# A change to a kernel

A Trainium2 kernel in raw Bass. Each change is traced through the code before it is run; then its result is given, and at the end why.

## The inputs

From the reference program:

~~~python
kernel_name = 'mk_decoder_preln_d2_seqx_r4_0a6ac5'
~~~

The reference program's inputs, by name, type and shape:

~~~text
x: float32 [8, 512, 256]
ctx_1024: float32 [8, 64, 256]
mask_BxSxS2_ff0: float32 [8, 512, 64]
L0_attn_w_attn: float32 [768, 256]
L0_attn_w_proj: float32 [256, 256]
L0_xattn_wq: float32 [256, 256]
L0_xattn_bq: float32 [256]
L0_xattn_wk: float32 [256, 256]
L0_xattn_bk: float32 [256]
L0_xattn_wv: float32 [256, 256]
L0_xattn_bv: float32 [256]
L0_xattn_wo: float32 [256, 256]
L0_xattn_bo: float32 [256]
L0_ffn_w_router: float32 [256]
L0_ffn_W_qkv: float32 [768, 256]
L0_ffn_W_out: float32 [256, 256]
L0_ffn_g1: float32 [256]
L0_ffn_g2: float32 [256]
L0_ffn_W1: float32 [682, 256]
L0_ffn_W2: float32 [682, 256]
L0_ffn_W3: float32 [256, 682]
L1_attn_qkv_w: float32 [768, 256]
L1_attn_proj_w: float32 [256, 256]
L1_attn_proj_b: float32 [256]
L1_attn_q_norm_w: float32 [16]
L1_attn_k_norm_w: float32 [16]
L1_xattn_WQ_w: float32 [256, 256]
L1_xattn_WQ_b: float32 [256]
L1_xattn_WK_w: float32 [256, 256]
L1_xattn_WK_b: float32 [256]
L1_xattn_WV_w: float32 [256, 256]
L1_xattn_WV_b: float32 [256]
L1_xattn_WO_w: float32 [256, 256]
L1_xattn_WO_b: float32 [256]
L1_ffn_w_up: float32 [8, 1024, 256]
L1_ffn_w_down: float32 [8, 256, 1024]
L1_ffn_b_up: float32 [8, 1024]
L1_ffn_b_down: float32 [8, 256]
L1_ffn_w_router: float32 [8, 256]
~~~

## The kernel

This version passes the check below. Parts that the changes do not touch are left out, as marked.

~~~python
from contextlib import ExitStack
import numpy as np
import concourse.bass as bass
from concourse import mybir
F32 = mybir.dt.float32
BF16 = mybir.dt.bfloat16
I32 = mybir.dt.int32
U32 = mybir.dt.uint32
ALU = mybir.AluOpType
ACT = mybir.ActivationFunctionType
AX = mybir.AxisListType.X
P = 128
B, S, D, H = 8, 512, 256, 16
HD = D // H
TT = S // P
KD = D // P
NG, GH = 4, 4
# ... lines 18 to 62 left out
def self_attention(nc, c, name, w_qk, w_v, w_o, causal, norm_weights=None, x_in=None, out_bias=None):
    norm = norm_weights is not None
    made = []
    N = B * NG
# ... lines 67 to 70 left out
    PROBS = 3 if causal else 2
    with ExitStack() as ctx:
# ... lines 73 to 100 left out
        if causal:
# ... lines 102 to 132 left out
        score_full, exp_done, later_cleared, pv_done = sem("score_full"), sem("exp_done"), sem("later_cleared"), sem("pv_done")
# ... lines 134 to 142 left out
        def width(j):
            return S - P * j if causal else S
        def maximum_of(i):
            return (i % GH, TT - 1 - i // GH) if causal else (i // TT, i % TT)
        def chunk(b, g, j):
            n = 4 * b + g
            work = []
            if j == MT_STEP and n + 1 < N:
                work.append(("mt", n + 1))
            if j == 1 and n == N - 1:
# ... lines 153 to 173 left out
        closing = [("ot", N - 1), ("ob", B - 1, 1), ("e", B - 1, 0), ("e", B - 1, 1)]
# ... lines 175 to 179 left out
        def bank_read(what, *of):
            if what == "mt":
                return shift_copied, of[0] + 1
            if what == "ot":
                return last_divided, of[0] - (N - 2) + 1
# ... lines 185 to 189 left out
        with nc.Block() as block:
# ... lines 191 to 253 left out
                        out_load(b - 1, 1)
                    if more:
                        store(b + 1, 0)
                        stack(b + 1, 0)
                    out_store(4 * b)
                    place_shift(4 * b + 2)
                    if more:
                        store(b + 1, 1)
                        stack(b + 1, 1)
                    out_store(4 * b + 1)
                    place_shift(4 * b + 3)
                    out_load(b, 0)
                    if more:
                        stack(b + 1, 2)
                        out_store(4 * b + 2)
                        place_shift(4 * b + 4)
                        stack(b + 1, 3)
            @block.gpsimd
            def _(pool):
                def inverse_deviation(b):
                    pool.wait_ge(ln_aggr, TT * b + TT)
                    wait(pool, ln_done, TT * b)
                    pool.tensor_scalar(var_eps[:], mean_var[:, :, 1], 1e-5, None, ALU.add).then_inc(ln_eps, 1)
                    pool.wait_ge(ln_eps, b + 1)
                    pool.tensor_tensor(rstd[:], var_eps[:], c.minus_half[:, 0:TT], ALU.pow).then_inc(ln_rstd, 1)
                def add_bias(b):
                    if norm:
                        pool.wait_ge(ln_done, TT * b + TT)
                        pool.tensor_tensor(c.x[:, b], c.x[:, b], bias[:].unsqueeze(1).to_broadcast([P, TT, D]), ALU.add).then_inc(x_biased, 1)
                def square(b, i):
                    pool.wait_ge(qk_copied, 4 * b + i + 1)
                    wait(pool, ss_full, 4 * b + i - 1)
                    pool.tensor_tensor(squares[:, i % 2], qk_raw[:, i], qk_raw[:, i], ALU.mult).then_inc(sq_done, 1)
                def scale_rows(b, i):
                    pool.wait_ge(ss_rstd, 4 * b + i + 1)
                    wait(pool, rest_done, 4 * (b - 1) + i + 1)
                    pool.tensor_tensor(qk[:, i], qk_raw[:, i], r_rms[:, i % 2], ALU.mult).then_inc(qk_normed, 1)
                def third_part(b, i):
                    pool.wait_ge(part1_cut, 4 * b + i + 1)
                    pool.tensor_tensor(parts[:, i, 2], rest[:, i], parts[:, i, 1], ALU.subtract).then_inc(part2_cut, 1)
                def clear_later(n, j):
                    u = 4 * n + j
                    pool.wait_ge(exp_done, 4 * u + 4)
                    square_now = probs[:, GH * (u % PROBS):GH * (u % PROBS) + GH, 0:P]
                    pool.affine_select(out=square_now, in_=square_now, compare_op=ALU.is_ge, fill=0.0, base=0,
                                       pattern=[[0, GH], [1, P]], channel_multiplier=-1).then_inc(later_cleared, 1)
                def cut_shift(n):
                    now, p = n % 2, shift_parts[:, n % 2]
                    pool.wait_ge(max_read, 16 * n + 16)
                    wait(pool, mt_full, n - 1)
                    pool.tensor_copy(p[:, :, 0], neg_max[:, now]).then_inc(shift_cut, 1)
                    pool.wait_ge(shift_cut, 4 * n + 1)
                    pool.tensor_tensor(shift_rest[:, now], neg_max[:, now], p[:, :, 0], ALU.subtract).then_inc(shift_cut, 1)
                    pool.wait_ge(shift_cut, 4 * n + 2)
                    pool.tensor_copy(p[:, :, 1], shift_rest[:, now]).then_inc(shift_cut, 1)
                    pool.wait_ge(shift_cut, 4 * n + 3)
                    pool.tensor_tensor(p[:, :, 2], shift_rest[:, now], p[:, :, 1], ALU.subtract).then_inc(shift_cut, 1)
                if norm:
                    pool.memset(rms_eps[:], 1e-6).then_inc(eps_ready, 1)
                    inverse_deviation(0)
                    pool.wait_ge(gains_loaded, 32)
                    pool.tensor_scalar(gains[:, 0:1], gains[:, 0:1], HD ** -0.5, None, ALU.mult).then_inc(scaled, 1)
                else:
                    pool.wait_ge(qk_loaded, 16)
                    pool.tensor_scalar(wqk[:, :, 0:D], wqk[:, :, 0:D], HD ** -0.5, None, ALU.mult).then_inc(scaled, 1)
                    inverse_deviation(0)
                inverse_deviation(1)
                pool.memset(values[:, :, :, :, HD:], 1.0).then_inc(ones_ready, 1)
                pool.wait_ge(ones_ready, 1)
                pool.memset(k_stack[SHIFT:KROWS], 1.0).then_inc(ones_ready, 1)
                pool.wait_ge(ones_ready, 2)
                if causal:
                    pool.memset(later[:, 0:S - P], 0.0).then_inc(later_ready, 1)
                    pool.tensor_copy(later[:, S - P:S], c.causal_qk[:]).then_inc(later_ready, 1)
                for i in ITEMS:
                    third_part(0, i)
                cut_shift(0)
                if norm:
                    pool.wait_ge(bias_loaded, 16)
                    add_bias(0)
                    square(1, 0)
                    square(1, 1)
                if causal:
                    for n in range(N):
                        b, g = n // NG, n % NG
                        if n + 1 < N:
                            cut_shift(n + 1)
                        for j in range(TT):
                            clear_later(n, j)
                            if b + 1 < B and g < 2 and j in (1, 2):
                                third_part(b + 1, 2 * g + j - 1)
                            if b + 2 < B and (g, j) == (1, 0):
                                inverse_deviation(b + 2)
                else:
                    for b in range(B):
                        cut_shift(4 * b + 1)
                        if b + 1 < B:
                            if norm:
                                scale_rows(b + 1, 0)
                                scale_rows(b + 1, 1)
                            third_part(b + 1, 0)
                            if norm:
                                square(b + 1, 2)
                            third_part(b + 1, 1)
                            if norm:
                                square(b + 1, 3)
                        cut_shift(4 * b + 2)
                        if b + 1 < B:
                            if norm:
                                scale_rows(b + 1, 2)
                                scale_rows(b + 1, 3)
                            if b + 2 < B:
                                inverse_deviation(b + 2)
                            third_part(b + 1, 2)
                            third_part(b + 1, 3)
                            add_bias(b + 1)
                        cut_shift(4 * b + 3)
                        if b + 1 < B:
                            cut_shift(4 * b + 4)
                        if norm and b + 2 < B:
                            square(b + 2, 0)
                            square(b + 2, 1)
            @block.scalar
            def _(act):
                act.preload_act_table_set("natural_log_exp_and_others")
                act.wait_ge(scaled, 1)
                if norm:
                    act.wait_ge(eps_ready, 1)
                def transposed(b, k):
                    act.wait_ge(xt_full, 2 * b + k + 1)
                    wait(act, v_full, 2 * b)
                    act.activation(xnT[:, k], general[:, bank("xt", b, k)], ACT.Copy).then_inc(xt_copied, 1)
                def projected(b, i):
                    if norm:
                        act.wait_ge(qk_full, 4 * b + i + 1)
                        wait(act, qk_normed, 4 * (b - 1) + i + 1)
                        act.activation(qk_raw[:, i], general[:, bank("p", b, i)], ACT.Copy).then_inc(qk_copied, 1)
                    else:
                        first_part(b, i)
                def mean_square(b, i):
                    act.wait_ge(ss_full, 4 * b + i + 1)
                    wait(act, qk_normed, 4 * b + i - 1)
                    act.activation(log_ms[:, i % 2], general[:, bank("s", b, i)], ACT.Ln, bias=rms_eps[:], scale=1.0 / HD).then_inc(ss_log, 1)
                    act.wait_ge(ss_log, 4 * b + i + 1)
                    act.activation(r_rms[:, i % 2], log_ms[:, i % 2], ACT.Exp, scale=-0.5).then_inc(ss_rstd, 1)
                def first_part(b, i):
                    wait(act, parts_stored[i // 2], 32 * b)
                    if norm:
                        act.wait_ge(qk_normed, 4 * b + i + 1)
                        act.activation(parts[:, i, 0], qk[:, i], ACT.Copy, scale=gains[:, i % 2:i % 2 + 1]).then_inc(part0_cut, 1)
                    else:
                        act.wait_ge(qk_full, 4 * b + i + 1)
                        act.activation(parts[:, i, 0], general[:, bank("p", b, i)], ACT.Copy).then_inc(part0_cut, 1)
                def second_part(b, i):
                    act.wait_ge(rest_done, 4 * b + i + 1)
                    act.activation(parts[:, i, 1], rest[:, i], ACT.Copy).then_inc(part1_cut, 1)
                def copy_shift(n):
                    act.wait_ge(mt_full, n + 1)
                    wait(act, shift_placed[(n - 2) % NG], 48 * ((n - 2) // NG) + 48 if n >= 2 else 0)
                    act.activation(shift[:, n % 2], general[0:3 * GH, bank("mt", n)], ACT.Copy).then_inc(shift_copied, 1)
                def copy_out(n):
                    act.wait_ge(pv_done, 4 * n + 4)
                    wait(act, out_stored[n % 2], 16 * (n // 2))
                    act.activation(o_raw[:, n % 2], out_ps[:], ACT.Copy).then_inc(o_copied, 1)
                def inverted(b, half):
                    act.wait_ge(out_loaded[half], 32 * b + 32)
                    act.activation(sums[:, half], sums[:, half], ACT.Ln).then_inc(sums_logged, 1)
                    act.wait_ge(sums_logged, 2 * b + half + 1)
                    act.activation(sums[:, half], sums[:, half], ACT.Exp, scale=-1.0).then_inc(sums_inverted, 1)
                def exponentials(n, i):
                    j, h = i // GH, i % GH
                    w = width(j)
                    act.wait_ge(score_full, 16 * n + i + 1)
                    if h == 0:
                        wait(act, pv_done, 4 * n + j - PROBS + 1)
                    act.activation(probs[:, GH * ((4 * n + j) % PROBS) + h, 0:w], score_ps[:, (16 * n + i) % 3, 0:w], ACT.Exp).then_inc(exp_done, 1)
# ... lines 430 to 437 stand in the diff
                            mean_square(b + 1, 1) if norm else projected(b + 1, 2)
                        if (g, j) == (0, 2) and more and norm:
                            projected(b + 1, 2)
                        if (g, j) == (0, 3) and more:
                            projected(b + 1, 3)
                        if norm and more and (g, j) in ((1, 0), (1, 1)):
                            mean_square(b + 1, 2 + j)
                        if (g, j) == (1, 2) and b >= 1:
                            inverted(b - 1, 1)
                        if (g, j) == (2, 3) and next2:
                            transposed(b + 2, 0)
                            transposed(b + 2, 1)
                        if (g, j) in ((3, 1), (3, 3)) and next2:
                            projected(b + 2, j // 2)
                        if (g, j) == (3, 0):
                            inverted(b, 0)
                        if (g, j) == (0, 0) and more and norm and b >= 0:
                            mean_square(b + 1, 0)
                        if norm and more:
# ... lines 457 to 463 stand in the diff
                                first_part(b + 1, 0)
                            if (g, j) == (0, 2):
                                first_part(b + 1, 1)
                                second_part(b + 1, 0)
                            if (g, j) == (0, 3):
                                second_part(b + 1, 1)
                            if (g, j) == (1, 1):
                                first_part(b + 1, 2)
                            if (g, j) == (1, 2):
                                first_part(b + 1, 3)
                            if (g, j) == (1, 3):
                                second_part(b + 1, 3)
                        if not norm and more:
                            if (g, j) == (0, 1):
                                second_part(b + 1, 0)
                                second_part(b + 1, 1)
                            if (g, j) == (1, 0):
                                pass
                            if (g, j) == (1, 1):
                                second_part(b + 1, 2)
                                second_part(b + 1, 3)
                def stack_keys(g):
                    act.wait_ge(parts_stored[0], 32)
                    for r, part in enumerate(K_PART):
                        act.dma_start(k_stack[HD * r:HD * r + HD, GH * g:GH * g + GH, :],
                                      scratch[1, 64 * g:64 * g + 64, part, :].rearrange("(h d) t -> d h t", d=HD)).then_inc(stacked[g], 16)
                transposed(0, 0)
                transposed(0, 1)
                if norm:
                    projected(0, 0)
                    projected(0, 1)
                    mean_square(0, 0)
                    mean_square(0, 1)
                    projected(0, 2)
                    first_part(0, 0)
                    projected(0, 3)
                    first_part(0, 1)
                    second_part(0, 0)
                    second_part(0, 1)
                    mean_square(0, 2)
                    mean_square(0, 3)
                    first_part(0, 2)
                    first_part(0, 3)
                    stack_keys(0)
                    second_part(0, 2)
                    second_part(0, 3)
                    stack_keys(1)
                    transposed(1, 0)
                    transposed(1, 1)
                else:
                    for i in ITEMS:
                        projected(0, i)
                        second_part(0, i)
                    stack_keys(0)
                    transposed(1, 0)
                    transposed(1, 1)
                    stack_keys(1)
                copy_shift(0)
                act.wait_ge(shift_copied, 1)
                for i in range(3):
                    act.dma_start(q_stack[SHIFT + i:SHIFT + i + 1, 0:GH, :], shift[GH * i:GH * i + GH, 0, :]).then_inc(shift_placed[0], 16)
                projected(1, 0)
                projected(1, 1)
                for n in range(N):
                    for i in range(16):
                        exponentials(n, i)
                        if i % 2 == 1:
                            between(n // NG, n % NG, i // GH, i % GH // 2)
                copy_out(N - 1)
                act.wait_ge(ob_full, 1)
                act.wait_ge(e_full, 2 * (B - 1))
                act.activation(oT[:, 1], general[:, bank("ob", B - 1, 1)], ACT.Copy).then_inc(o_done, 1)
            @block.vector
            def _(dve):
                def statistics(b, tiles):
                    if x_in is not None and tiles[0] == 0:
                        dve.wait_ge(x_loaded[b], 16)
                    wait(dve, ln_aggr, TT * b)
                    for t in tiles:
                        dve.bn_stats(stats[:, t], c.x[:, b, t]).then_inc(ln_stats, 1)
# ... lines 544 to 575 left out
                def maximum(n, i):
# ... lines 577 to 580 left out
                    w = P * (t + 1) if causal else S
                    if causal:
# ... lines 583 to 592 left out
                def divide(n):
                    i, g = n - (N - 2), n % NG
# ... lines 595 to 607 left out
                def between(b, g, j, half):
                    n, more, next2 = 4 * b + g, b + 1 < B, b + 2 < B
                    if half == 0:
                        if (g, j) == (3, 2):
                            normalise(b, 0)
                        if j == 2 and n == N - 1:
# ... lines 614 to 669 left out
                if causal:
# ... lines 671 to 677 left out
                for n in range(N):
                    for i in range(16):
                        if n + 2 < N:
# ... lines 681 to 683 left out
                divide(N - 1)
# ... lines 685 to 688 left out
            def _(pe):
                def transposes(b, k):
                    pe.wait_ge(ln_done, TT * b + TT)
                    for t in range(TT):
                        last = pe.transpose(general[:, bank("xt", b, k), P * t:P * t + P], xn[:, t, P * k:P * k + P], c.ident[:])
                    last.then_inc(xt_full, 1)
                def project(b, i):
                    if b == 0:
                        pe.wait_ge(qk_loaded, 16)
                        if not norm:
                            pe.wait_ge(scaled, 1)
                    pe.wait_ge(xt_copied, 2 * b + 2)
                    for k in range(KD):
                        last = pe.matmul(general[:, bank("p", b, i)], wqk[:, k, COLUMNS[i]:COLUMNS[i] + P], xnT[:, k],
                                         start=(k == 0), stop=(k == KD - 1))
                    last.then_inc(qk_full, 1)
                def sum_squares(b, i):
                    pe.wait_ge(sq_done, 4 * b + i + 1)
                    pe.matmul(general[:, bank("s", b, i)], c.head_ones[:], squares[:, i % 2], start=True, stop=True).then_inc(ss_full, 1)
                def value_rows(b, t):
                    if b == 0:
                        pe.wait_ge(v_loaded, 16)
                    for t2 in range(2):
                        tok = P * (2 * t + t2)
                        for k in range(KD):
                            last = pe.matmul(general[:, bank("v", b, t), D * t2:D * t2 + D], xnT[:, k, tok:tok + P], wv[:, k],
                                             start=(k == 0), stop=(k == KD - 1))
                    last.then_inc(v_full, 1)
                def turn_maxima(n):
                    pe.wait_ge(shift_cut, 4 * n + 4)
                    for t in range(TT):
                        last = pe.matmul(general[0:3 * GH, bank("mt", n), P * t:P * t + P],
                                         shift_parts[:, n % 2, t].rearrange("p i h -> p (i h)"), c.ident_b[:], start=True, stop=True)
                    last.then_inc(mt_full, 1)
                def turn_out(n):
                    pe.wait_ge(o_copied, n + 1)
                    for t in range(TT):
                        last = pe.transpose(general[:, bank("ot", n), P * t:P * t + P], o_raw[:, n % 2, P * t:P * t + P], c.ident[:])
                    last.then_inc(ot_full, 1)
                def turn_back(b, k):
                    pe.wait_ge(last_divided, 2)
                    for t in range(TT):
                        last = pe.transpose(general[:, bank("ob", b, k), P * t:P * t + P], o_tok[:, t], c.ident[:])
                    last.then_inc(ob_full, 1)
                def output(b, t):
                    if b == 0:
                        pe.wait_ge(o_loaded, 16)
                    pe.wait_ge(o_done, 2 * b + 2)
                    for t2 in range(2):
                        tok = P * (2 * t + t2)
                        for k in range(KD):
                            last = pe.matmul(general[:, bank("e", b, t), D * t2:D * t2 + D], oT[:, k, tok:tok + P], wo[:, k],
                                             start=(k == 0), stop=(k == KD - 1))
                    last.then_inc(e_full, 1)
                WORK = {"xt": transposes, "p": project, "s": sum_squares, "v": value_rows, "mt": turn_maxima, "ot": turn_out, "ob": turn_back,
                        "e": output}
                def side_work(what, *of):
                    m = place[(what, *of)]
                    if m >= 2:
                        pe.wait_ge(*bank_read(*uses[m - 2]))
                    WORK[what](*of)
                def max_tile(n, i):
                    b, g = n // NG, n % NG
                    h, t = GH * g + maximum_of(i)[0], maximum_of(i)[1]
                    if i == 0:
                        pe.wait_ge(stacked[g], 192 * b + 192)
                    wait(pe, max_read, 16 * n + i - 1)
                    w = P * (t + 1) if causal else S
                    last = pe.matmul(max_ps[:, i % 2, 0:w], q_stack[0:ROWS, h, P * t:P * t + P], k_stack[0:ROWS, h, 0:w],
                                     start=True, stop=True)
                    last.then_inc(max_full, 1)
                def score_tile(n, i):
                    b, g = n // NG, n % NG
                    j, head = i // GH, GH * g + i % GH
                    w, m = width(j), 16 * n + i
                    if i == 0:
                        pe.wait_ge(shift_placed[g], 48 * b + 48)
                    wait(pe, exp_done, m - 2)
                    last = pe.matmul(score_ps[:, m % 3, 0:w], k_stack[0:KROWS, head, P * j:P * j + P],
                                     q_stack[0:KROWS, head, S - w:S], start=True, stop=True)
# ... lines 769 to 778 stand in the diff
                    w = width(j)
                    for h in range(GH):
                        last = pe.matmul(out_ps[32 * h:32 * h + 32, S - w:S], values[:, b % 2, j, GH * g + h], probs[:, GH * ((4 * n + j) % PROBS) + h, 0:w],
                                         start=(j == 0), stop=(j == TT - 1), tile_position=(0, 32 * h))
                    last.then_inc(pv_done, 1)
                start_of_mt = opening.index(("mt", 0))
                spin(pe, c, out_ps, 20)
                for use in opening[:start_of_mt]:
                    if use[0] == "s":
                        spin(pe, c, out_ps, 4)
                    side_work(*use)
                spin(pe, c, out_ps, 12)
                for i in range(16):
                    max_tile(0, i)
                    spin(pe, c, out_ps, 1)
                spin(pe, c, out_ps, 3)
                side_work(*opening[start_of_mt])
                between = dict(zip((3, 9, 13), opening[start_of_mt + 1:]))
                for i in range(16):
                    max_tile(1, i)
                    if i in between:
                        side_work(*between[i])
                    else:
                        spin(pe, c, out_ps, 1)
                pe.wait_ge(ones_ready, 2)
                for n in range(N):
                    b, g = n // NG, n % NG
                    for j in range(TT):
                        for h in range(GH):
                            i = GH * j + h
# ... lines 809 to 815 stand in the diff
                with_values(N - 1, TT - 1)
                for use in closing:
                    side_work(*use)
    nc.clear_and_free_semaphores(made)
    nc.all_engine_barrier()
def cross_attention(nc, c, name, w_q, w_k, w_v, w_o, bias_q, bias_k, bias_v, bias_o, ctx_t, ctx_twice, mask, moments):
    made = []
    S2 = ctx_t.shape[1] // B
    NP = H // 2
    SETS = NP // 2
    def sem(what):
        s = nc.alloc_semaphore(f"{name}_{what}")
        made.append(s)
        return s
    with ExitStack() as ctx:
        def sb(what, shape, dt=F32):
            return ctx.enter_context(nc.sbuf_tensor(f"{name}_{what}", shape, dt))
        def ps(what, shape, dt=F32):
            return ctx.enter_context(nc.psum_tensor(f"{name}_{what}", shape, dt))
        wq, wk, wv, wo = (sb(what, [P, KD, D]) for what in ("wq", "wk", "wv", "wo"))
        bias = sb("bias", [P, 4])
        bias_row, out_bias = sb("bias_row", [P, D]), sb("out_bias", [P, D])
        ctx_all = sb("ctx_all", [P, KD, S])
        ctx_one = sb("ctx_one", [P, 2, KD, P])
        k_all = sb("k_all", [P, KD, B * S2])
        k_blocks = sb("k_blocks", [P, 3, 2, 8, S2])
        stats = sb("stats", [P, TT, 6])
        mean_var = sb("mean_var", [P, TT, 2])
        var_eps = sb("var_eps", [P, TT])
        rstd = sb("rstd", [P, TT])
        xn = sb("xn", [P, TT, D])
        xnT = sb("xnT", [P, KD, S])
        q = sb("q", [P, 3, 2, S])
        values = sb("values", [P, 2, NP, 32])
        neg_max = sb("neg_max", [P, 2, TT, H])
        shifts = sb("shifts", [P, 2, TT, 8, S2])
        probs = sb("probs", [P, NP, S])
        o_raw = sb("o_raw", [P, 4, S])
        r_sums = sb("r_sums", [P, 2, 2, 8])
        o_norm = sb("o_norm", [P, TT, D])
        oT = sb("oT", [P, KD, S])
        mask_in = sb("mask_in", [P, 2, TT, S2])
        with_mask = sb("with_mask", [P, 2, 2, 4, S2])
        next_stats = sb("next_stats", [P, TT, 6])
        general = ps("general", [P, 2, S])
        max_ps = ps("max_ps", [P, 2, S])
        score_ps = ps("score_ps", [P, 2, S])
        out_ps = ps("out_ps", [P, 2, S])
        ready, scaled = sem("ready"), sem("scaled")
        next_taken, next_aggr, next_eps, next_rstd = (sem(s) for s in ("next_taken", "next_aggr", "next_eps", "next_rstd"))
        k_loaded, q_loaded, rest_loaded = sem("k_loaded"), sem("q_loaded"), sem("rest_loaded")
        ctx_loaded = [sem(f"ctx_loaded{i}") for i in range(2)]
        ln_stats, ln_aggr, ln_eps, ln_rstd, ln_done = (sem(s) for s in ("ln_stats", "ln_aggr", "ln_eps", "ln_rstd", "ln_done"))
        xt_full, xt_copied, q_full, q_copied = (sem(s) for s in ("xt_full", "xt_copied", "q_full", "q_copied"))
        k_full, k_copied, k_blocked = sem("k_full"), sem("k_copied"), sem("k_blocked")
        v_full, v_half, v_copied = sem("v_full"), sem("v_half"), sem("v_copied")
        max_full, max_read, shifted = sem("max_full"), sem("max_read"), sem("shifted")
        score_full, exp_done = sem("score_full"), sem("exp_done")
        pv_full, o_copied, ot_full, sums_inverted, o_done = (sem(s) for s in ("pv_full", "o_copied", "ot_full", "sums_inverted", "o_done"))
        ob_full, ob_copied, e_full, x_biased, x_done = (sem(s) for s in ("ob_full", "ob_copied", "e_full", "x_biased", "x_done"))
        mask_loaded = [sem(f"mask_loaded{i}") for i in range(2)]
        mask_added = sem("mask_added")
        def order(b):
            more, next2, last = b + 1 < B, b + 2 < B, b - 1 >= 0
            steps = [("S", b, 0)]
            steps += [("ob", b - 1, 0)] * last + [("M", b + 1, 0)] * more + [("xt", b + 2, 0)] * next2
            steps += [("PV", b - 1, 1)] * last + [("xt", b + 2, 1)] * next2
            steps += [("S", b, 1)]
            steps += [("ot", b - 1, 2)] * last + [("M", b + 1, 1)] * more
            steps += [("ot", b - 1, 3)] * last + [("q", b + 2, 0)] * next2
            steps += [("S", b, 2)]
            steps += [("q", b + 2, 1)] * next2 + [("M", b + 1, 2)] * more + [("ob", b - 1, 1)] * last + [("PV", b, 0)]
            steps += [("e", b - 1, 0)] * last
            steps += [("S", b, 3)]
            steps += [("ot", b, 0)] + [("e", b - 1, 1)] * last + [("M", b + 1, 3)] * more
            steps += [("ot", b, 1)] + [("v", b + 1, 0)] * more
            return steps
        opening = [("xt", 0, 0), ("xt", 0, 1), ("k", 0, 0), ("k", 0, 1), ("q", 0, 0), ("q", 0, 1), ("xt", 1, 0), ("xt", 1, 1), ("v", 0, 0),
                   ("M", 0, 0), ("M", 0, 1), ("q", 1, 0), ("M", 0, 2), ("M", 0, 3), ("q", 1, 1)]
        closing = [("ob", B - 1, 0), ("PV", B - 1, 1)] + [("ot", B - 1, 2), ("ot", B - 1, 3), ("ob", B - 1, 1)]
# ... lines 896 to 905 left out
        with nc.Block() as block:
# ... lines 907 to 983 left out
            def _(act):
# ... lines 985 to 994 left out
                def exponentials(b, s):
                    act.wait_ge(score_full, SETS * b + s + 1)
                    wait(act, pv_full, 2 * (b - 1) + s // 2 + 1 if b else 0)
                    act.activation(probs[:, 2 * s:2 * s + 2], score_ps[:], ACT.Exp).then_inc(exp_done, 1)
                def copy_out(b, half):
                    act.wait_ge(pv_full, 2 * b + half + 1)
                    wait(act, ot_full, TT * (b - 1) + 2 * half + 2 if b else 0)
                    act.activation(o_raw[:, 2 * half:2 * half + 2], out_ps[:], ACT.Copy).then_inc(o_copied, 1)
# ... lines 1003 to 1019 left out
                for b in range(B):
# ... lines 1021 to 1026 left out
                    if b >= 1:
                        copy_out(b - 1, 1)
# ... lines 1029 to 1038 left out
                    copy_out(b, 0)
                    exponentials(b, 3)
                turned_back(B - 1, 0)
                copy_out(B - 1, 1)
# ... lines 1043 to 1154 left out
            def _(pe):
# ... lines 1156 to 1212 left out
                def scores(b, s):
                    half = s // 2
                    pe.wait_ge(shifted, 2 * b + half + 1)
                    wait(pe, exp_done, SETS * b + s)
# ... lines 1217 to 1227 left out
                def with_values(b, half):
                    pe.wait_ge(exp_done, SETS * b + 2 * half + 2)
# ... lines 1230 to 1249 left out
def routed_cross_attention(nc, c, name, w_q, w_k, w_v, w_o, bias_q, bias_k, bias_v, bias_o, ctx_t, ctx_twice, router):
# ... lines 1251 to 1258 left out
    with ExitStack() as ctx:
# ... lines 1260 to 1286 left out
        column, before = sb("column", [P, P]), sb("before", [P, P])
# ... lines 1288 to 1311 left out
        score_full, exp_done = sem("score_full"), sem("exp_done")
# ... lines 1313 to 1357 left out
        with nc.Block() as block:
# ... lines 1359 to 1469 left out
            def _(act):
# ... lines 1471 to 1480 left out
                def exponentials(b, s):
                    act.wait_ge(score_full, SETS * b + s + 1)
                    wait(act, pv_full, 2 * (b - 1) + s // 2 + 1 if b else 0)
                    act.activation(probs[:, 2 * s:2 * s + 2], score_ps[:], ACT.Exp).then_inc(exp_done, 1)
                def copy_out(b, half):
                    act.wait_ge(pv_full, 2 * b + half + 1)
                    wait(act, out_stored[half], 16 * b)
                    act.activation(o_raw[:, 2 * half:2 * half + 2], out_ps[:], ACT.Copy).then_inc(o_copied, 1)
# ... lines 1489 to 1518 left out
                for b in range(B):
# ... lines 1520 to 1525 left out
                    if b >= 1:
                        copy_out(b - 1, 1)
# ... lines 1528 to 1539 left out
                    copy_out(b, 0)
# ... lines 1541 to 1544 left out
                copy_out(B - 1, 1)
# ... lines 1546 to 1697 left out
            def _(pe):
# ... lines 1699 to 1756 left out
                def scores(b, s):
                    half = s // 2
                    pe.wait_ge(shifted, 2 * b + half + 1)
                    wait(pe, exp_done, SETS * b + s)
# ... lines 1761 to 1771 left out
                def with_values(b, half):
                    pe.wait_ge(exp_done, SETS * b + 2 * half + 2)
# ... lines 1774 to 1795 left out
def mixture_of_depths(nc, c, routed):
# ... lines 1797 to 1812 left out
    with ExitStack() as ctx:
# ... lines 1814 to 1845 left out
        score_full, max_done, exp_done, sums_inverted, probs_scaled, turned, turned_copied = (
            sem(s) for s in ("score_full", "max_done", "exp_done", "sums_inverted", "probs_scaled", "turned", "turned_copied"))
# ... lines 1848 to 1890 left out
        with nc.Block() as block:
# ... lines 1892 to 1944 left out
            def _(act):
# ... lines 1946 to 1957 left out
                def exponentials(n):
                    act.wait_ge(max_done, n + 1)
                    wait(act, turned, n - 2)
                    for g in range(GH):
                        act.activation(probs[:, n % 3, g], score_ps[:, n % 2, P * g:P * g + P], ACT.Exp, bias=neg_max[:, n % 4, g:g + 1],
                                       accum_out=sums[:, n % 4, g:g + 1]).then_inc(exp_done, 1)
                def copy_out(q):
                    act.wait_ge(pv_done, NG * q + NG)
                    wait(act, attn_full, q - 1)
                    act.activation(attended[:, q % 2], out_ps[:], ACT.Copy).then_inc(attended_copied, 1)
# ... lines 1968 to 1990 left out
                for i in range(STEPS):
# ... lines 1992 to 1998 left out
                    if i >= 6 and (i - 6) % NG == 0 and (i - 6) // NG < B:
                        copy_out((i - 6) // NG)
# ... lines 2001 to 2010 left out
            def _(dve):
# ... lines 2012 to 2031 left out
                def maxima(n):
                    dve.wait_ge(score_full, n + 1)
                    wait(dve, exp_done, GH * (n - 3))
                    dve.tensor_reduce(neg_max[:, n % 4], score_ps[:, n % 2].rearrange("p (g k) -> p g k", g=GH), AX, ALU.max,
                                      negate=True).then_inc(max_done, 1)
                def invert(n):
                    dve.wait_ge(exp_done, GH * n + GH)
# ... lines 2039 to 2100 left out
            def _(pe):
# ... lines 2102 to 2127 left out
                def scores(n):
# ... lines 2129 to 2131 left out
                    wait(pe, exp_done, GH * (n - 1))
# ... lines 2133 to 2721 left out
~~~

## The check

Each version is built for the chip and then run in the instruction-level simulator with its race detector on. The run must end, and the outputs must be finite and agree with the reference within bounds. A version can fail by a data race, a semaphore race, a deadlock, NaN or inf, wrong values, a read of memory that it has not written, or a refusal by the build. The simulator fills memory that was never written with NaN and refuses most reads of bytes that still belong to an earlier tile. The race detector takes semaphore waits and drains, with what follows from them, as order. Queue order serves between TensorE's matmuls and transposes, except in the row-tile case below; on another engine it does not order a compute instruction's write after an earlier compute instruction's read, whatever the distance. It also counts as data races, when nothing orders them, two engines on one PSUM bank and 32-partition quadrant, reads included; two matmuls from different row tiles of one tiling mode into one bank and quadrant; and two Pool instructions in which different Q7 cores both read or both write the same 16 partitions, the cores being counted from each operand's start partition. A wait on an engine's compute instruction covers its earlier compute instructions. Most reads of SBUF or PSUM bytes last written under another tensor's name are refused, padding included.

## Change 1, to the kernel above

~~~diff
--- before.py
+++ after.py
@@ -430,8 +430,6 @@
                 def between(b, g, j, half):
                     n, more, next2 = 4 * b + g, b + 1 < B, b + 2 < B
                     if half == 0:
-                        if causal and j == 1 and n >= 1:
-                            copy_out(n - 1)
                         if j == MT_STEP + 1 and n + 1 < N:
                             copy_shift(n + 1)
                         if (g, j) == (0, 1) and more:
@@ -457,7 +455,7 @@
                             if (g, j) == (1, 3):
                                 second_part(b + 1, 2)
                     else:
-                        if not causal and j == 0 and n >= 1:
+                        if j == 0 and n >= 1:
                             copy_out(n - 1)
                         if norm and more:
                             if (g, j) == (0, 1):
@@ -769,10 +767,7 @@
                     last.then_inc(score_full, 1)
                 def with_values(n, j):
                     b, g = n // NG, n % NG
-                    if causal:
-                        pe.wait_ge(later_cleared, 4 * n + j + 1)
-                    else:
-                        pe.wait_ge(exp_done, 16 * n + 4 * j + 4)
+                    pe.wait_ge(exp_done, 16 * n + 4 * j + 4)
                     if j == 0:
                         pe.wait_ge(v_copied, 2 * b + 2)
                         wait(pe, o_copied, n)
@@ -809,7 +804,7 @@
                             score_tile(n, i)
                             if n + 2 < N:
                                 max_tile(n + 2, i)
-                            if h == (3 if causal else 1) and (n, j) != (0, 0):
+                            if h == 1 and (n, j) != (0, 0):
                                 with_values(*((n, j - 1) if j else (n - 1, TT - 1)))
                         for use in chunk(b, g, j):
                             side_work(*use)
~~~

### Trace

1. The hunks, in order.
 - Scalar `between`, half 0: the causal `copy_out(n - 1)` at j == 1 goes. It touches `pv_done`, `out_stored`, `out_ps`, `o_raw`, `o_copied`.
 - Scalar `between`, half 1: `copy_out(n - 1)` at j == 0 now runs for both values of `causal`.
 - PE `with_values`: the wait on `later_cleared` goes; both cases wait `exp_done` for 16n + 4j + 4. It touches `probs` slots.
 - PE main loop: causal `with_values` moves from h == 3 to h == 1. It touches `out_ps` and `pv_done`.
 - For `causal` false, all four reduce to the old code.

2. First, the moved copy. The scalar loop calls `between(..., i // GH, i % GH // 2)` at odd i. The old place was j = 1, half 0, so i = 5; the new one is j = 0, half 1, so i = 3. Could it wait on something behind it? `copy_out(n - 1)` waits `pv_done` for 4(n-1) + 4 = 4n. For n = 1 that is 4, given by `with_values(0, 3)`, which PE now issues at n = 1, j = 0, h = 1, just after `score_tile(1, 1)` and `max_tile(3, 1)`. It waits `exp_done` for 16, and all 16 exponentials of n = 0 precede on the scalar queue. No cycle forms here.

3. The other direction: `with_values(n, 0)` at j = 1, h = 1 waits `wait(pe, o_copied, n)`. For n = 1 the copy comes after `exponentials(1, 3)`, which needs `score_tile(1, 3)`, issued before i = 5. For n = 15 the same offsets hold. The last group's copy is the untouched `copy_out(N - 1)`. The overwrite of `out_ps` therefore stays behind the copy.

4. Does the earlier h = 1 starve the scores? At j = 2, `with_values(n, 1)` waits `exp_done` for 16n + 8, needing exponentials up to i = 7, whose scores were issued in j = 1. `exponentials` at j = 2, h = 0 waits `pv_done` for 4n + 2 - 3 + 1 = 4n, met by `with_values(n - 1, 3)` in j = 0. At j = 3 it waits for 4n + 1, met by `with_values(n, 0)` in j = 1. No deadlock appears in the printed lines.

5. Now the removed wait. Pool `clear_later(n, j)` waits `pool.wait_ge(exp_done, 4 * u + 4)` with u = 4n + j, then runs `pool.affine_select(out=square_now, in_=square_now, ...)` on `probs[:, GH * (u % PROBS):..., 0:P]`, in place, and increments `later_cleared`. PE `with_values(n, j)` reads `probs[:, GH * ((4 * n + j) % PROBS) + h, 0:w]`. With n = 0, j = 0: slots 0 to 3, columns 0 to 127 written by Pool, columns 0 to 511 read by PE. Both start on `exp_done` >= 4. Middle trip n = 1, j = 2: u = 6, slots 0 to 3 again, both on `exp_done` >= 28. Last, n = N - 1, j = 3: w = 128, so the whole read is the square that Pool rewrites. The threshold is the same for both engines, so neither comes after the other.

6. Does another Pool semaphore order the two? Pool issues `cut_shift(n + 1)` before `clear_later(n, 0)`, so PE's `turn_maxima(n + 1)` on `shift_cut` 4(n+1) + 4 covers clears only through group n - 1. When `with_values(n, 0..2)` issue, nothing later from Pool's `shift_cut` has been waited for. `with_values(n - 1, 3)` at the start of group n follows `turn_maxima(n)` and `score_tile(n, 0)` on `shift_placed`; both derive from `cut_shift(n)`, which precedes `clear_later(n - 1, 0)`. `part2_cut` increments lie after some clears only in some groups, and the stores they feed serve the next b. For n = 0, j = 0 no printed line supplies an order. The engines run unsynchronised except through semaphores, as the Trainium skill's architecture page says.

7. A second consequence: `exponentials` reuses a slot after `wait(act, pv_done, 4 * n + j - PROBS + 1)`. Formerly `pv_done` implied `later_cleared`; now it does not, so the scalar write of u + 3 has also lost its direct cover against the Pool rewrite of u. Values would also be wrong where PE reads unmasked probabilities above the diagonal.

8. Is the causal branch live? The call sites of `self_attention` are left out. `causal` is a parameter, the branch builds `later` from `c.causal_qk`, and the kernel name says decoder, so a causal call is very likely.

9. Weighing: copy placement and deadlock close. The unsynchronised Pool rewrite against PE's read of the same `probs` bytes remains, on every schedule, from the first `with_values(0, 0)`. Wrong values are a later result of the same fault. The forecast is a data race.

Verdict before the run: it fails with a data race (chance of passing: 3 in 100).

### Result

The version failed with a data race.

~~~text
RaceCondition: Single-core race (core 0)
READ(self0_probs) without proper synchronization with prior op WRITE(self0_probs) which is Pool instruction #39, but this READ is only synchronized with Pool instructions through #38.
Prior Instruction I-990 :  PL TensorScalarAffineSelect wait:S[self0_exp_done]>=4 out=[dt.float32@self0_probs_set:[[6144, 128], [512, 4], [1, 128]]] in=[R[Pool_zero], dt.float32@self0_probs_set:[[6144, 128], [512, 4], [1, 128]]] base=0 pattern=[[0, 4], [1, 128]] channel_multiplier=-1 compare_op=AluOpType.is_ge fill_value=nan  update:S[self0_later_cleared]++1
Current Instruction I-5418 :  PE Matmult wait:S[self0_v_copied]>=2 out=[dt.float32@self0_out_ps_set:[[512, 32], [1, 512]]] in=[dt.float32@self0_probs_set:[[6144, 128], [1, 512]], dt.float32@self0_values_set:[[4096, 128], [1, 32]]] start_tensor_calc=True stop_tensor_calc=False tile_size=(128, 32) tile_position=(0, 0) 
~~~

## Trying a fix

Step 5 found this fault. Prior I-990, Pool #39 waiting `self0_exp_done` >= 4, is `clear_later(0, 0)`; current I-5418 is the head-0 matmul of `with_values(0, 0)`, ordered only through #38. The causal branch needs its `later_cleared` wait back; that also restores step 7's cover.

~~~diff
--- before.py
+++ after.py
@@ -768,5 +768,8 @@
                 def with_values(n, j):
                     b, g = n // NG, n % NG
-                    pe.wait_ge(exp_done, 16 * n + 4 * j + 4)
+                    if causal:
+                        pe.wait_ge(later_cleared, 4 * n + j + 1)
+                    else:
+                        pe.wait_ge(exp_done, 16 * n + 4 * j + 4)
                     if j == 0:
                         pe.wait_ge(v_copied, 2 * b + 2)
~~~

`later_cleared` at 4n + j + 1 puts each read after its clear, and `pv_done` again covers slot reuse. The moved copy and h == 1 stay. The new risk is a cycle: `with_values(n, 2)` at g = 1 now stands behind `third_part(b + 1, 2)`, hence `second_part(b + 1, 2)` after exponential 7; score 7 is already issued. Only the left-out vector order could still close a cycle, which looks unlikely. Chance of passing: 88 in 100.

The patched version passed the check.

The run confirms that the restored wait ends the race and that no cycle closes in the simulator; the patched version was not run on a chip. The patch cures the fault and gives up only the removal of the `later_cleared` wait; the moved copy and h == 1 stay. The forecast's "Only the left-out vector order" claims too much: parts of `chunk` and the lines that issue the stores behind `out_stored` are left out too. The forecast guessed at the vector lines.

## Why change 1 failed

The deciding rule is the checker's: only waits and drains, with what follows from them, order two engines. The Trainium skill's architecture page agrees that engines synchronise only through semaphores. In the kernel before the change, `pe.wait_ge(later_cleared, 4 * n + j + 1)` protected the read.

A chip could be harmed too: the same page calls unsynchronised access to one memory a real hazard, and PE could use unmasked probabilities.

The trace in hindsight. Step 5 decided it, by finding equal thresholds on both sides of one buffer; recounted, u = 6 gives 6 % 3 = 0, and 16 + 8 + 4 = 28 on PE matches 4·6 + 4 on Pool. Step 8 rested on left-out call sites; the message settles it, since `clear_later` is called only in the causal branch. Step 6 holds for the first pair. Step 7's second exposure is gone from the patched version, because `pv_done` again follows `later_cleared`. The no-cycle findings of steps 2 to 4 were argued for the weaker wait; the patched version, with the longer chain through Pool, ran to its end.

To carry over. When a wait on a middle engine's semaphore is replaced by a wait on that engine's own input semaphore, check whether the middle engine and the consumer touch the same bytes, at least one of them writing, with no other wait or drain that orders the two. A rewrite in place, as here, is one such case.
